# A change to a kernel

A Trainium2 kernel in Tile for eight cores. Each change is traced through the code before it is run; then its result is given, and at the end why.

## The inputs

From the reference program:

~~~python
kernel_name = 'mk_early_fusion_d1_tok_img768_r4_27a20b'
~~~

The reference program's inputs, by name, type and shape, before any split over the cores:

~~~text
x: bfloat16 [16, 3, 112, 112]
txt: bfloat16 [16, 128, 192]
L0_tok_W: bfloat16 [768, 192]
L0_tok_b: bfloat16 [192]
L0_tok_cls_token: bfloat16 [1, 1, 192]
L0_attn_w_qkv: bfloat16 [576, 192]
L0_attn_b_qkv: bfloat16 [576]
L0_attn_w_out: bfloat16 [192, 192]
L0_attn_b_out: bfloat16 [192]
L0_ffn_router_w: bfloat16 [8, 192]
L0_ffn_probe_w: bfloat16 [24, 192]
L0_ffn_router_emb: bfloat16 [8, 24]
L0_ffn_fatigue: bfloat16 [8]
L0_ffn_energy: bfloat16 [8]
L0_ffn_w_fast1: bfloat16 [8, 192, 768]
L0_ffn_w_slow1: bfloat16 [8, 192, 768]
L0_ffn_h_fast1: bfloat16 [8, 192, 768]
L0_ffn_m_gate1: bfloat16 [8]
L0_ffn_b1: bfloat16 [8, 768]
L0_ffn_w_fast2: bfloat16 [8, 768, 192]
L0_ffn_w_slow2: bfloat16 [8, 768, 192]
L0_ffn_h_fast2: bfloat16 [8, 768, 192]
L0_ffn_m_gate2: bfloat16 [8]
L0_ffn_b2: bfloat16 [8, 192]
~~~

## The kernel

This version passes the check below.

~~~python
from concourse import bass, mybir
from concourse.libnrt import PhysicalAddress
from concourse.masks import make_identity
from concourse.replica_groups import get_dma_mask_from_physical, logical_to_physical_core_id
F32 = mybir.dt.float32
BF = mybir.dt.bfloat16
FH = mybir.dt.float16
U32 = mybir.dt.uint32
I32 = mybir.dt.int32
ET = mybir.EngineType
AF = mybir.ActivationFunctionType
ALU = mybir.AluOpType
AX = mybir.AxisListType
ALL = ("core_a", "core_b", "hbm")
GROUPS = [list(range(8))]
E_DIM = 192
NH = 12
def input_shard_spec():
    spec = {"x": (ALL, None, None, None), "txt": (ALL, None, None)}
    for n in ("w_fast1", "w_slow1", "h_fast1", "w_fast2", "w_slow2", "h_fast2"):
        spec["L0_ffn_" + n] = (ALL, None, None)
    spec["L0_ffn_m_gate1"] = (ALL,)
    spec["L0_ffn_m_gate2"] = (ALL,)
    spec["L0_ffn_b1"] = (ALL, None)
    return spec
def kernel(tc, ins, outs):
    nc = tc.nc
    out = outs[0]
    V, S, P, T, SY = nc.vector, nc.scalar, nc.gpsimd, nc.tensor, nc.sync
    g = lambda n: ins["L0_ffn_" + n]
    KP = lambda a: 96 + a
    seg = lambda ap: ap.rearrange("p (s c) -> p s c", c=206)[:, :, 0:178]
    with (
        tc.sbuf_pool(name="sb", bufs=1) as sb,
        tc.sbuf_pool(name="hp", bufs=1) as hp,
    ):
        def ld(eng, shape, src, name):
            t = sb.tile(shape, BF, name=name)
            eng.dma_start(out=t[:], in_=src)
            return t
        tile = lambda shape, dt, name: sb.tile(shape, dt, name=name)
        xs = tile([48, 157, 16], BF, "xs")
        h0t = tile([128, 2, E_DIM], BF, "h0t")
        wtok = tile([48, 16, E_DIM], BF, "wtok")
        wqkv = tile([72, 8, E_DIM], BF, "wqkv")
        wout = tile([96, 2, E_DIM], BF, "wout")
        tokb = tile([1, E_DIM], BF, "tokb")
        clsv = tile([1, E_DIM], BF, "clsv")
        brow = tile([97, 576 + 192 + 16], BF, "brow")
        wf1, hf1, ws1 = [tile([97, 2, 768], BF, n) for n in ("wf1", "hf1", "ws1")]
        wf2, hf2, ws2 = [tile([128, 6, E_DIM], BF, n) for n in ("wf2", "hf2", "ws2")]
        rw = tile([8, E_DIM], BF, "rw")
        pw = tile([24, E_DIM], BF, "pw")
        emb = tile([8, 24], BF, "emb")
        b2 = tile([8, E_DIM], BF, "b2")
        mg = tile([128, 2], BF, "mg")
        mg32 = tile([128, 2], F32, "mg32")
        ident = tile([128, 128], FH, "ident")
        identb = tile([128, 128], BF, "identb")
        indp = tile([1, 128], BF, "indp")
        indc = tile([1, 128], BF, "indc")
        nhalf = tile([128, 3], F32, "nhalf")
        w1m = tile([128, 2, 768], BF, "w1m")
        w2m = tile([128, 6, E_DIM], BF, "w2m")
        w1all = tile([128, 8, 2, 768], BF, "w1all")
        w2all = tile([128, 8, 6, E_DIM], BF, "w2all")
        xT = tile([97, 2, 412], FH, "xT")
        x2T = tile([97, 2, 412], FH, "x2T")
        oT = tile([97, 2, 3, 128], FH, "oT")
        qT = tile([128, 3, 412], FH, "qT")
        kT = tile([128, 3, 412], FH, "kT")
        qa = tile([128, 3, 384], FH, "qa")
        wqT = tile([97, 2, 2, NH, 32], FH, "wqT")
        wvT = tile([97, 2, E_DIM], FH, "wvT")
        woT = tile([97, 2, E_DIM], FH, "woT")
        msp = tile([128, 3, 3, 4, 32], FH, "msp")
        vT = tile([128, 2, NH, 17], FH, "vT")
        vP = tile([128, 2, NH, 17], FH, "vP")
        PL = NH * 178 + 32
        pT02 = tile([128, 2, PL], FH, "pT02")
        pT1 = tile([128, PL], FH, "pT1")
        pv02 = pT02[:, :, 16 : PL - 16].rearrange("p i (h q) -> p h i q", h=NH)
        pv1 = pT1[:, 16 : PL - 16].rearrange("p (h q) -> p h q", h=NH)
        iot = tile([128, 3, 8], F32, "iot")
        iotf = tile([128, 768], FH, "iotf")
        ones = tile([128, 128], BF, "ones")
        tri = tile([128, 128], BF, "tri")
        x2b = tile([128, 3, 256], BF, "x2b")
        ysb2 = [tile([128, 2, 512], BF, f"yb{i}") for i in range(2)]
        ysort = tile([128, 2, 1080], BF, "ysort")
        evp = tile([128, 8, E_DIM], BF, "evp")
        evt = tile([128, 8, 2, E_DIM], BF, "evt")
        wr = tile([97, 2, 40], FH, "wr")
        xw = xs[:, 1:157, :].rearrange("p (i t) x -> p i (t x)", i=2)[:, :, 0:784].rearrange("p i (h w) -> p i h w", h=7)
        def ld(eng, t, src):
            eng.dma_start(out=t, in_=src)
        def loads():
            V.memset(xs[:, 0:1, :], 0.0)
            V.memset(xs[:, 50:79, :], 0.0)
            for s in range(2):
                ld(P, h0t[64 * s : 64 * s + 64, :, :], ins["txt"].rearrange("i (p s) e -> s p i e", s=2)[s])
            ld(S, wtok[:], ins["L0_tok_W"].rearrange("(p x) e -> p x e", p=48))
            for c in range(3):
                for i in range(2):
                    ld((SY, P if c == 2 else S)[i], xw[16 * c : 16 * c + 16, i],
                       ins["x"][i, c, :, :].rearrange("(hp py) w -> py hp w", py=16))
            ld(SY, wqkv[:], ins["L0_attn_w_qkv"].rearrange("(p t) e -> p t e", t=8))
            ld(SY, brow[96:97, 0:576], ins["L0_attn_b_qkv"][:].unsqueeze(0))
            for t, n in ((wf1, "w_fast1"), (hf1, "h_fast1"), (ws1, "w_slow1")):
                ld(SY, t[0:96, :, :], g(n)[0, :, :].rearrange("(p a) f -> p a f", a=2))
            ld(SY, wf1[96:97, 1, :], g("b1")[:, :])
            for t, n in ((wf2, "w_fast2"), (hf2, "h_fast2"), (ws2, "w_slow2")):
                ld(SY, t[:], g(n)[0, :, :].rearrange("(p m) c -> p m c", m=6))
            ld(SY, wout[:], ins["L0_attn_w_out"].rearrange("(p t) e -> p t e", t=2))
            ld(SY, brow[96:97, 576:768], ins["L0_attn_b_out"][:].unsqueeze(0))
            ld(SY, rw[:], g("router_w")[:, :])
            ld(SY, pw[:], g("probe_w")[:, :])
            ld(SY, emb[:], g("router_emb")[:, :])
            ld(SY, b2[:], g("b2")[:, :])
            ld(SY, brow[96:97, 768:776], g("energy")[:].unsqueeze(0))
            ld(SY, brow[96:97, 776:784], g("fatigue")[:].unsqueeze(0))
        def constants():
            make_identity(nc, ident[:])
            ld(P, tokb[:], ins["L0_tok_b"][:].unsqueeze(0))
            ld(P, clsv[:], ins["L0_tok_cls_token"][0, :, :])
            for i in range(2):
                ld(P, mg[:, i : i + 1], g(f"m_gate{i + 1}")[:].unsqueeze(0).to_broadcast([128, 1]))
            P.memset(nhalf[:], -0.5)
            P.memset(indp[:], 0.0)
            P.memset(indp[:, 1:50], 1.0)
            P.memset(indp[:, 79:128], 1.0)
            P.memset(indc[:], 0.0)
            P.memset(indc[:, 0:1], 1.0)
            P.memset(indc[:, 78:79], 1.0)
            P.memset(ones[:], 1.0)
            V.memset(msp[:], 0.0)
            V.tensor_copy(identb[:], ident[:])
            V.memset(wqT[:], 0.0)
            V.memset(wqT[96:97, 1, 1, :, 16:17], 1.0)
            V.memset(xT[96:97, :, :], 1.0)
            V.memset(kT[:, :, 178:206], 0.0)
            V.memset(qT[:, :, 178:206], 0.0)
        def constants2():
            P.memset(vT[:, :, :, 16:17], 1.0)
            P.memset(vP[:], 0.0)
            P.memset(vP[0:50, 0, :, 16:17], 1.0)
            P.memset(vP[64:128, 1, :, 16:17], 1.0)
            for p in (pT02[:, :, 0:16], pT02[:, :, PL - 16 : PL], pT1[:, 0:16], pT1[:, PL - 16 : PL]):
                P.memset(p, 1.0)
            P.iota(iot[:], pattern=[[0, 3], [1, 8]], base=0, channel_multiplier=0, allow_small_or_imprecise_dtypes=True)
            P.iota(iotf[:], pattern=[[1, 768]], base=1, channel_multiplier=0, allow_small_or_imprecise_dtypes=True)
            P.memset(w1m[96:128, 0, :], 0.0)
            P.memset(w1m[96:128, 1, :], 0.0)
            P.memset(t1[96:97, 1, :], 0.0)
            P.affine_select(out=tri[:], in_=ones[:], compare_op=ALU.is_ge, fill=0.0, base=0, pattern=[[1, 128]], channel_multiplier=-1)
        t1 = tile([97, 2, 768], BF, "t1")
        t2 = tile([128, 6, E_DIM], BF, "t2")
        fl = lambda t: t.rearrange("p m c -> p (m c)")
        def scale2():
            S.activation(fl(t2[:]), fl(ws2[:]), AF.Copy, scale=mg32[:, 1:2])
        def add1():
            V.tensor_tensor(out=fl(wf1[0:96]), in0=fl(wf1[0:96]), in1=fl(hf1[0:96]), op=ALU.add)
        def scale1():
            V.tensor_scalar(out=fl(t1[0:96]), in0=fl(ws1[0:96]), scalar1=mg32[0:96, 0:1], scalar2=None, op0=ALU.mult)
        def merge1(a):
            src = lambda t: t[0 : 96 + a, a, :].rearrange("p (k m) -> p m k", m=6)
            P.tensor_tensor(out=w1m[0 : 96 + a, a, :].rearrange("p (m k) -> p m k", m=6), in0=src(t1), in1=src(wf1), op=ALU.add)
        def add2():
            P.tensor_tensor(out=fl(wf2[:]), in0=fl(wf2[:]), in1=fl(hf2[:]), op=ALU.add)
        def spread():
            with tc.collective(replica_groups=GROUPS, shared_outs=[w1all[:], w2all[:]], sems=2) as cc:
                s1, s2 = cc.sems
                def cast(dst, src, sem):
                    return cc.remote_dma_broadcast_einops(
                        dst[:].rearrange("p r a f -> p r (a f)"), fl(src[:]), remote_sem=sem, repeat="R p f -> S p R f")
                i1 = cast(w1all, w1m, s1)
                late_memsets()
                P.tensor_tensor(out=fl(w2m[:]), in0=fl(wf2[:]), in1=fl(t2[:]), op=ALU.add)
                i2 = cast(w2all, w2m, s2)
                cc.wait_inc(s1, i1, acquire=[w1all[:]])
                cc.wait_inc(s2, i2, acquire=[w2all[:]])
        def late_memsets():
            P.memset(x2b[:, :, 96:128], 0.0)
            P.memset(x2b[:, :, 224:256], 0.0)
            P.memset(x2b[:, :, 224:225], 1.0)
            for i in range(2):
                P.memset(ysb2[i][:, :, 0:356], 0.0)
            P.memset(ysort[:, :, 712:768], 0.0)
            P.memset(x2T[96:97, :, :], 1.0)
            P.memset(oT[96:97, :, :, :], 1.0)
            P.memset(wr[96:97, :, :], 0.0)
        h0p = sb.tile([128, E_DIM], F32, name="h0p")
        h0 = [h0t[:, 0, :], h0p[:], h0t[:, 1, :]]
        def ln_stats(src, name):
            st = hp.tile([128, 6], F32, name=f"st{name}")
            V.bn_stats(out=st[:], in_=src)
            mv = hp.tile([128, 2], F32, name=f"mv{name}")
            V.bn_aggr(out=mv[:], in_=st[:])
            ve = hp.tile([128, 1], F32, name=f"ve{name}")
            V.tensor_scalar(out=ve[:], in0=mv[:, 1:2], scalar1=1e-5, scalar2=None, op0=ALU.add)
            rs = hp.tile([128, 1], F32, name=f"rs{name}")
            P.tensor_tensor(out=rs[:], in0=ve[:], in1=nhalf[:, 0:1], op=ALU.pow)
            return mv, rs
        def ln_norm(src, st, name):
            xn = hp.tile([128, E_DIM], FH, name=f"xn{name}")
            V.tensor_scalar(out=xn[:], in0=src, scalar1=st[0][:, 0:1], scalar2=st[1][:], op0=ALU.subtract, op1=ALU.mult)
            return xn
        with tc.psum_pool(name="psB", bufs=3) as psB:
            sct = lambda dt=F32, shape=None: psB.tile(shape or [128, 4, 256], dt, name="sc")
            po1 = psB.tile([128, 512], F32, name="po1", bufs=1)
            po02 = psB.tile([128, 2, 256], F32, name="po02", bufs=1)
            pe = po1[:, 0:E_DIM]
            def untranspose(pt, xn):
                for a in range(2):
                    T.transpose(pt[:, a, :], xn[:, 96 * a : 96 * a + 96], ident[:])
            with tc.manual_schedule(engines={ET.PE, ET.DVE, ET.Activation, ET.Pool, ET.SP}):
                loads()
                constants()
                for i in range(10):
                    T.matmul(po02[:].rearrange("p a f -> p (a f)"), lhsT=msp[:, 0, 0, :, :].rearrange("p j d -> p (j d)"),
                             rhs=msp[:].rearrange("p t g j d -> p (t g j d)")[:, 0:512], start=True, stop=True)
                sa = [ln_stats(h0[t], f"a{t}") for t in (0, 2)]
                xn0 = ln_norm(h0[0], sa[0], "a0")
                xn2 = ln_norm(h0[2], sa[1], "a2")
                for x in range(16):
                    T.matmul(pe, lhsT=xs[:, 0:128, x], rhs=wtok[:, x, :], start=(x == 0), stop=False)
                T.matmul(pe, lhsT=indp[:], rhs=tokb[:], start=False, stop=False)
                T.matmul(pe, lhsT=indc[:], rhs=clsv[:], start=False, stop=True)
                s1 = ln_stats(pe, "a1")
                S.copy(h0p[:], pe)
                add1()
                constants2()
                pval = po1[:, 256:257]
                T.matmul(pval, lhsT=indp[:], rhs=ones[0:1, 0:1], start=True, stop=False)
                T.matmul(pval, lhsT=indc[:], rhs=ones[0:1, 0:1], start=False, stop=True)
                pt0 = sct(FH, [96, 2, 128])
                untranspose(pt0, xn0)
                V.tensor_copy(xT[0:96, :, 0:128], pt0[:])
                pt2 = sct(FH, [96, 2, 128])
                untranspose(pt2, xn2)
                S.copy(xT[0:96, :, 256:384], pt2[:])
                pwq = sct(BF, [96, 2, 1024])
                for a in range(2):
                    for t in range(8):
                        T.transpose(pwq[:, a, 72 * t : 72 * t + 72], wqkv[:, t, 96 * a : 96 * a + 96], identb[0:72, 0:72])
                wsrc = lambda a, k: pwq[:, a, 0:576].rearrange("e (t p) -> e t p", p=72)[:, :, 24 * k : 24 * k + 24]
                wsrch = lambda a, k: wsrc(a, k).rearrange("e t (h y) -> e h y t", y=2)
                wdst = lambda a, k: wqT[0:96, a, k, :, 0:16].rearrange("e h (y t) -> e h y t", y=2)
                for a in range(2):
                    S.mul(wdst(a, 0), wsrch(a, 0), 0.25)
                S.mul(wqT[96:97, 1, 0, :, 0:16], brow[96:97, 0:192].rearrange("p (h d) -> p h d", h=NH), 0.25)
                xn1 = ln_norm(h0p[:], s1, "a1")
                for a in range(2):
                    V.tensor_copy(wdst(a, 1), wsrch(a, 1))
                V.tensor_copy(mg32[:], mg[:])
                V.tensor_copy(wqT[96:97, 1, 1, :, 0:16], brow[96:97, 192:384].rearrange("p (h d) -> p h d", h=NH))
                pt1 = sct(FH, [96, 2, 128])
                untranspose(pt1, xn1)
                S.copy(xT[0:96, :, 128:256], pt1[:])
                padv = hp.tile([128, 1], F32, name="padv")
                V.tensor_scalar(out=padv[:], in0=pval, scalar1=99.0, scalar2=-99.0, op0=ALU.mult, op1=ALU.add)
                V.tensor_scalar(out=iot[:, 1, :], in0=iot[:, 1, :], scalar1=padv[:], scalar2=None, op0=ALU.add)
                def project(gq):
                    for qk in (1, 0):
                        pp = sct(F32, [128, 1024])
                        for a in range(2):
                            T.matmul(pp[:, 0:356], lhsT=wqT[0 : KP(a), a, qk, 4 * gq : 4 * gq + 4, :], rhs=seg(xT[0 : KP(a), a, :]), start=(a == 0), stop=(a == 1))
                        (V.tensor_copy if gq + qk == 0 else S.copy)(seg((qT, kT)[qk][:, gq, :]), pp[:, 0:356].rearrange("p (s c) -> p s c", s=2))
                def values():
                    pv = sct()
                    for t in range(3):
                        for a in range(2):
                            T.matmul(pv[:, t, 0:192], lhsT=xT[0 : KP(a), a, 128 * t : 128 * t + 128], rhs=wvT[0 : KP(a), a, :], start=(a == 0), stop=(a == 1))
                    pvv = pv[:, :, 0:192].rearrange("p t (h d) -> p t h d", h=NH)
                    S.copy(vT[:, :, :, 0:16], pvv[:, 0:3:2])
                    S.copy(vP[0:50, 0, :, 0:16], pvv[0:50, 1])
                    S.copy(vP[64:128, 1, :, 0:16], pvv[64:128, 1])
                    V.memset(vP[64:78, 1, :, :], 0.0)
                def scores(ps, kind, gq, jp, lhs, rhs, w):
                    for i in range(2):
                        for jj in range(2):
                            j = 2 * jp + jj
                            if kind == "T":
                                c0, m, off, slot = 256 * i, 128, 0, i
                            else:
                                c0, m, off, slot = 128 + 64 * i, 64, 64 * i, 0
                            T.matmul(ps[off : off + m, 2 * jj + slot, 0:178],
                                     lhsT=lhs[32 * j : 32 * j + 32, gq, c0 : c0 + m],
                                     rhs=rhs[32 * j : 32 * j + 32, gq, 206 * i : 206 * i + 178],
                                     start=True, stop=True, tile_position=(32 * j, off))
                def maxes(gq, kind, jp):
                    ps = sct()
                    scores(ps, kind, gq, jp, qT, kT, 0)
                    js = slice(2 * jp, 2 * jp + 2)
                    pv = ps[:].rearrange("p (j t) c -> p j t c", j=2)
                    if kind == "T":
                        V.tensor_reduce(out=msp[:, 0::2, gq, js, 16].rearrange("p t j -> p j t"), in_=pv[:, :, :, 0:178], axis=AX.X, op=ALU.max, negate=True)
                    else:
                        V.tensor_reduce(out=msp[:, 1, gq, js, 16], in_=pv[:, :, 0, 0:178], axis=AX.X, op=ALU.max, negate=True)
                def fold(gq):
                    pm = sct(F32, [128, 1024])
                    T.matmul(pm[:, 0:384], lhsT=ident[:], rhs=qT[:, gq, 0:384], start=True, stop=False)
                    for t in range(3):
                        T.matmul(pm[:, 128 * t : 128 * t + 128], lhsT=msp[:, t, gq, :, :].rearrange("p j d -> p (j d)"), rhs=ident[:], start=False, stop=(t == 2))
                    S.copy(qa[:, gq, :], pm[:, 0:384])
                def exps(gq, kind, jp):
                    ps = sct()
                    scores(ps, kind, gq, jp, kT, qa, 1)
                    pv = ps[:].rearrange("p (j t) c -> p j t c", j=2)
                    h = 4 * gq + 2 * jp
                    if kind == "T":
                        S.activation(pv02[:, h : h + 2, :, :], pv[:, :, :, 0:178], AF.Exp)
                    else:
                        S.activation(pv1[:, h : h + 2, :], pv[:, :, 0, 0:178], AF.Exp)
                def av(gq, ts):
                    for t in ts:
                        for h in range(4 * gq, 4 * gq + 4):
                            hs = slice(17 * h, 17 * h + 17)
                            c0 = 16 + h * 178
                            if t != 1:
                                i = t // 2
                                c0 += 50 * i
                                T.matmul(po02[:, i, hs], lhsT=pT02[:, i, c0 : c0 + 128], rhs=vT[:, i, h, :], start=True, stop=False)
                                T.matmul(po02[:, i, hs], lhsT=pT1[:, c0 : c0 + 128], rhs=vP[:, i, h, :], start=False, stop=True)
                            else:
                                av1(h, 1)
                                if h % 4 < 3 or h == NH - 1:
                                    av1(h, 0)
                                if h % 4 == 0 and h:
                                    av1(h - 1, 0)
                def av1(h, i):
                    hs = slice(17 * h, 17 * h + 17)
                    c1 = 16 + h * 178 + (128 if i == 0 else -14)
                    o_ = po1[64 * i : 64 * i + 64, hs]
                    T.matmul(o_, lhsT=pT02[:, i, c1 : c1 + 64], rhs=vT[:, i, h, :], start=True, stop=False)
                    T.matmul(o_, lhsT=pT1[:, c1 : c1 + 64], rhs=vP[:, i, h, :], start=False, stop=True)
                units = [("T", 0), ("T", 1), ("P", 0), ("P", 1)]
                scale1()
                project(0)
                merge1(0)
                merge1(1)
                for a in range(2):
                    S.copy(wvT[0:96, a, :].rearrange("e (p t) -> e p t", t=8), wsrc(a, 2).rearrange("e t p -> e p t"))
                S.copy(wvT[96:97, 1, :], brow[96:97, 384:576])
                for n, u in enumerate(units):
                    maxes(0, *u)
                    if n == 0:
                        project(1)
                    if n == 2:
                        scale2()
                add2()
                spread()
                for gq in range(2):
                    for n, u in enumerate(units):
                        maxes(gq + 1, *u)
                        if n == 0:
                            fold(gq)
                        else:
                            exps(gq, *units[n - 1])
                        if gq == 0 and n == 1:
                            project(2)
                        if gq == 0 and n == 2:
                            values()
                    exps(gq, *units[3])
                av(0, (0, 2, 1))
                fold(2)
                av(1, (0, 2))
                exps(2, *units[0])
                exps(2, *units[1])
                av(1, (1,))
                exps(2, *units[2])
                exps(2, *units[3])
                pw_ = sct(BF, [96, 2, 1024])
                for t in range(2):
                    for a in range(2):
                        T.transpose(pw_[:, t, 96 * a : 96 * a + 96], wout[:, t, 96 * a : 96 * a + 96], identb[0:96, 0:96])
                for t in range(2):
                    V.tensor_copy(woT[0:96, :, t::2], pw_[:, t, 0:192].rearrange("p (a f) -> p a f", a=2))
                V.tensor_copy(woT[96:97, 1, :], brow[96:97, 576:768])
                sq = hp.tile([8, 24], F32, name="sq")
                nsq = hp.tile([8, 2], F32, name="nsq")
                V.tensor_tensor(out=sq[:], in0=emb[:], in1=emb[:], op=ALU.mult)
                V.tensor_reduce(out=nsq[:, 0:1], in_=sq[:], axis=AX.X, op=ALU.add)
                V.tensor_scalar(out=nsq[:, 1:2], in0=nsq[:, 0:1], scalar1=1e-24, scalar2=None, op0=ALU.max)
                rn = hp.tile([8, 1], F32, name="rn")
                P.tensor_tensor(out=rn[:], in0=nsq[:, 1:2], in1=nhalf[0:8, 0:1], op=ALU.pow)
                ef = hp.tile([97, 8], F32, name="ef")
                V.tensor_tensor(out=ef[96:97, :], in0=brow[96:97, 768:776], in1=brow[96:97, 776:784], op=ALU.subtract)
                V.tensor_scalar(out=wr[96:97, 1, 0:8], in0=ef[96:97, :], scalar1=0.1, scalar2=None, op0=ALU.mult)
                gn = hp.tile([8, 1], F32, name="gn")
                V.tensor_tensor(out=gn[:], in0=nsq[:, 0:1], in1=rn[:], op=ALU.mult)
                V.tensor_scalar(out=gn[:], in0=gn[:], scalar1=0.02 / E_DIM, scalar2=0.02 / E_DIM, op0=ALU.mult, op1=ALU.add)
                rwb = hp.tile([8, E_DIM], FH, name="rwb")
                V.tensor_scalar(out=rwb[:], in0=rw[:], scalar1=gn[:], scalar2=None, op0=ALU.add)
                embu = hp.tile([8, 24], FH, name="embu")
                V.tensor_scalar(out=embu[:], in0=emb[:], scalar1=rn[:], scalar2=0.02, op0=ALU.mult, op1=ALU.mult)
                pr_ = sct(FH, [96, 2048])
                T.transpose(pr_[0:24, 0:8], embu[:], ident[0:8, 0:8])
                for a in range(2):
                    T.transpose(pr_[:, 16 + 8 * a : 24 + 8 * a], rwb[:, 96 * a : 96 * a + 96], ident[0:8, 0:8])
                ebT = hp.tile([24, 8], FH, name="ebT")
                V.tensor_copy(ebT[:], pr_[0:24, 0:8])
                V.tensor_copy(wr[0:96, :, 0:8], pr_[:, 16:32].rearrange("p (a f) -> p a f", a=2))
                av(2, (0, 2, 1))
                pal = sct(F32, [96, 4, 256])
                ppt = sct(BF, [96, 2048])
                for a in range(2):
                    T.matmul(pal[:, 2 * a, 0:8], lhsT=pw[:, 96 * a : 96 * a + 96], rhs=ebT[:], start=True, stop=True)
                    T.transpose(ppt[:, 24 * a : 24 * a + 24], pw[:, 96 * a : 96 * a + 96], identb[0:24, 0:24])
                S.copy(wr[0:96, :, 8:16], pal[:, 0:3:2, 0:8])
                S.copy(wr[0:96, :, 16:40], ppt[:, 0:48].rearrange("p (a f) -> p a f", a=2))
                pos = [po02[:, 0, 0:204], po1[:, 0:204], po02[:, 1, 0:204]]
                pos = [p.rearrange("p (h d) -> p h d", h=NH) for p in pos]
                acc = sb.tile([128, 3, E_DIM], F32, name="acc")
                ons = [hp.tile([128, NH, 16], FH, name=f"on{t}") for t in range(3)]
                rcs = [hp.tile([128, NH, 1], F32, name=f"rc{t}") for t in range(3)]
                st2 = [None] * 3
                def stage1a(t):
                    V.reciprocal(out=rcs[t][:], in_=pos[t][:, :, 16:17])
                def stage1b(t):
                    V.tensor_tensor(out=ons[t][:], in0=pos[t][:, :, 0:16], in1=rcs[t][:].to_broadcast([128, NH, 16]), op=ALU.mult)
                    pt = sct(FH, [96, 2, 128])
                    untranspose(pt, ons[t][:].rearrange("p h d -> p (h d)"))
                    S.copy(oT[0:96, :, t, :], pt[:])
                def stage2(t):
                    pj = sct(F32, [128, 1024])[:, 0:E_DIM]
                    for a in range(2):
                        T.matmul(pj, lhsT=oT[0 : KP(a), a, t, :], rhs=woT[0 : KP(a), a, :], start=(a == 0), stop=(a == 1))
                    V.tensor_tensor(out=acc[:, t, :], in0=pj, in1=h0[t], op=ALU.add)
                    st2[t] = ln_stats(acc[:, t, :], f"b{t}")
                prs = {}
                def stage3(t):
                    xn = ln_norm(acc[:, t, :], st2[t], f"b{t}")
                    P.tensor_copy(x2b[:, t, :].rearrange("p (a c) -> p a c", a=2)[:, :, 0:96], xn[:].rearrange("p (c a) -> p a c", a=2))
                    pt = sct(FH, [96, 2, 128])
                    untranspose(pt, xn)
                    S.copy(x2T[0:96, :, 128 * t : 128 * t + 128], pt[:])
                ns = hp.tile([128, 3], F32, name="ns")
                ni = hp.tile([128, 3], F32, name="ni")
                lg = hp.tile([128, 3, 8], F32, name="lg")
                mx = hp.tile([128, 3, 8], F32, name="mx")
                mi = hp.tile([128, 3, 8], U32, name="mi")
                pq = hp.tile([128, 3, 24], F32, name="pq")
                def stage4(t):
                    pr = prs[t] = po1[:, 256 + 64 * t : 256 + 64 * t + 40]
                    for a in range(2):
                        T.matmul(pr, lhsT=x2T[0 : KP(a), a, 128 * t : 128 * t + 128], rhs=wr[0 : KP(a), a, :], start=(a == 0), stop=(a == 1))
                    S.activation(pq[:, t, :], pr[:, 16:40], AF.Square, accum_out=ns[:, t : t + 1])
                def stage5(t):
                    V.tensor_scalar(out=ns[:, t : t + 1], in0=ns[:, t : t + 1], scalar1=1e-24, scalar2=None, op0=ALU.max)
                    P.tensor_tensor(out=ni[:, t : t + 1], in0=ns[:, t : t + 1], in1=nhalf[:, 0:1], op=ALU.pow)
                def stage6(t):
                    V.tensor_scalar(out=lg[:, t, :], in0=prs[t][:, 8:16], scalar1=ni[:, t : t + 1], scalar2=None, op0=ALU.mult)
                    V.tensor_tensor(out=lg[:, t, :], in0=prs[t][:, 0:8], in1=lg[:, t, :], op=ALU.add)
                def stage7(t):
                    V.max(out=mx[:, t, :], in_=lg[:, t, :])
                    V.max_index(out=mi[:, t, :], in_max=mx[:, t, :], in_values=lg[:, t, :])
                stage1a(0)
                stage1a(2)
                stage1b(0)
                stage1b(2)
                stage1a(1)
                stage2(0)
                stage1b(1)
                stage2(2)
                stage3(0)
                stage2(1)
                stage3(2)
                stage4(0)
                stage3(1)
                stage4(2)
                stage5(0)
                stage4(1)
                stage5(2)
                stage6(0)
                stage5(1)
                stage6(2)
                stage7(0)
                stage7(2)
                stage6(1)
                stage7(1)
                mm = hp.tile([128, 3, 2, 2, 8], BF, name="mm")
                iob = iot[:].unsqueeze(2).to_broadcast([128, 3, 2, 8])
                mib = mi[:, :, 0:2].unsqueeze(3).to_broadcast([128, 3, 2, 8])
                V.tensor_tensor(out=mm[:, :, :, 0, :], in0=iob, in1=mib, op=ALU.is_equal)
                V.tensor_tensor(out=mm[:, :, :, 1, :], in0=iob, in1=mib, op=ALU.is_gt)
                pcnt = po02[:].rearrange("p a f -> p (a f)")
                ptot = pcnt[:, 0:16].rearrange("p (k e) -> p k e", k=2)
                prk = pcnt[:, 256:280].rearrange("p (k e) -> p k e", k=3)
                for t in range(3):
                    for j in range(2):
                        T.matmul(ptot, lhsT=ones[:], rhs=mm[:, t, j, :, :], start=(t + j == 0), stop=(t + j == 3))
                for t in range(3):
                    seq = [(tri, t, j) for j in range(2)] + [(ones, u, j) for u in range(t) for j in range(2)]
                    for n, (w, u, j) in enumerate(seq):
                        T.matmul(prk[:, t, :], lhsT=w[:], rhs=mm[:, u, j, 0, :], start=(n == 0), stop=(n == len(seq) - 1))
                cnt = hp.tile([1, 16], I32, name="cnt")
                msum = hp.tile([128, 3, 8], F32, name="msum")
                V.tensor_tensor(out=msum[:], in0=mm[:, :, 0, 0, :], in1=mm[:, :, 1, 0, :], op=ALU.add)
                V.tensor_scalar(out=cnt[:, 0:8], in0=ptot[0:1, 0, :], scalar1=1.0, scalar2=None, op0=ALU.max)
                V.tensor_copy(cnt[:, 8:16], ptot[0:1, 1, :])
                rk = sb.tile([128, 3, 8], F32, name="rk")
                V.tensor_tensor(out=rk[:], in0=prk, in1=msum[:], op=ALU.mult)
                offs = sb.tile([128, 1, 8], F32, name="offs")
                V.tensor_copy(offs[:], ptot[:, 1:2, :])
        why = "counts are clamped to 1..356 and offsets to 0..712 by construction"
        NMAX = 356
        gs = [sb.tile([128, 3, NMAX], BF, name=f"gs{i}") for i in range(3)]
        xg = [sb.tile([128, 2, 512], BF, name=f"xg{i}") for i in range(3)]
        hr = [sb.tile([128, 2, 512], BF, name=f"hr{i}") for i in range(3)]
        hx = [sb.tile([128, 6, 512], BF, name=f"hx{i}") for i in range(2)]
        gp = sb.tile([128, 3, 2, 768], FH, name="gp")
        gpa = sb.tile([128, 3, 768], FH, name="gpa")
        gpT = sb.tile([128, 6, 384], FH, name="gpT")
        with tc.psum_pool(name="psD", bufs=4) as psD:
            sh = lambda ap, eng, e: ap.shape_from_register(eng.shape_register(e))
            def onehot(e):
                for t in range(3):
                    V.tensor_scalar(out=gs[e % 3][:, t, :], in0=iotf[:, 0:NMAX], scalar1=rk[:, t, e : e + 1], scalar2=None, op0=ALU.is_equal)
            def gather(e):
                px = psD.tile([128, 2, 512], F32, name="pp")
                for a in range(2):
                    for t in range(3):
                        T.matmul(sh(px[:, a, 0:NMAX], T, e), lhsT=x2b[:, t, 128 * a : 128 * a + 128], rhs=sh(gs[e % 3][:, t, :], T, e), start=(t == 0), stop=(t == 2))
                S.activation(sh(xg[e % 3][:, :, 0:NMAX], S, e), sh(px[:, :, 0:NMAX], S, e), AF.Copy)
            def fc1(e, mps):
                for mp in mps:
                    ph = psD.tile([128, 2, 512], F32, name="pp")
                    for mi_ in range(2):
                        m = 2 * mp + mi_
                        for a in range(2):
                            T.matmul(sh(ph[:, mi_, 0:NMAX], T, e), lhsT=w1all[:, e, a, 128 * m : 128 * m + 128], rhs=sh(xg[e % 3][:, a, 0:NMAX], T, e), start=(a == 0), stop=(a == 1))
                    r = hr[mp]
                    if e < 5 and mp > 0:
                        S.activation(sh(r[:, :, 0:NMAX], S, e), sh(ph[:, :, 0:NMAX], S, e), AF.Relu)
                    else:
                        V.tensor_scalar(out=sh(r[:, :, 0:NMAX], V, e), in0=sh(ph[:, :, 0:NMAX], V, e), scalar1=0.0, scalar2=None, op0=ALU.max)
                    S.activation(sh(hx[e % 2][:, 2 * mp : 2 * mp + 2, 0:NMAX], S, e), sh(r[:, :, 0:NMAX], S, e), AF.Square)
            def fc2(e):
                py = psD.tile([128, 2, 512], F32, name="pp")
                for a in range(2):
                    for m in range(6):
                        T.matmul(sh(py[:, a, 0:NMAX], T, e), lhsT=w2all[:, e, m, 64 * a : 64 * a + 128], rhs=sh(hx[e % 2][:, m, 0:NMAX], T, e), start=(m == 0), stop=(m == 5))
                if e < 4:
                    S.activation(sh(ysb2[e % 2][:, :, 0:NMAX], S, e), sh(py[:, :, 0:NMAX], S, e), AF.Copy)
                else:
                    V.tensor_scalar(out=sh(ysb2[e % 2][:, :, 0:NMAX], V, e), in0=sh(py[:, :, 0:NMAX], V, e), scalar1=1.0, scalar2=None, op0=ALU.mult)
                (V if e == 7 else P).tensor_copy(ysort[:, :, bass.ds(orr[e], NMAX)], ysb2[e % 2][:, :, 0:NMAX])
            def scat(k):
                pt = psD.tile([128, 2, 1024], FH, name="pp")
                for t in range(3):
                    T.transpose(pt[:, 0, 128 * t : 128 * t + 128], gpa[:, t, 128 * k : 128 * k + 128], ident[:])
                S.copy(gpT[:, k, :], pt[:, 0, 0:384])
            def load_counts(et, eng, dims):
                _, nr = nc.values_load_multi_w_load_instructions(cnt[0:1, 0:8], engines=[et], min_val=1, max_val=NMAX, skip_runtime_bounds_check_because=why)
                for e in range(0, 8, 4):
                    eng.move_shape([eng.shape_register(e + i) for i in range(4)], [[(1, nr[e + i])] + dims for i in range(4)])
            slot = sb.tile([128, 3, 2], F32, name="slot")
            g12 = sb.tile([128, 3, 2, 1], F32, name="g12")
            gT = sb.tile([8, 3, 128], BF, name="gT")
            def slots():
                rko = hp.tile([128, 3, 1, 8], F32, name="rko")
                V.tensor_tensor(out=rko[:, :, 0, :], in0=rk[:], in1=offs[:].to_broadcast([128, 3, 8]), op=ALU.add)
                rks = hp.tile([128, 3, 2, 8], F32, name="rks")
                V.tensor_tensor(out=rks[:], in0=mm[:, :, :, 0, :], in1=rko[:].to_broadcast([128, 3, 2, 8]), op=ALU.mult)
                d = hp.tile([128, 3, 1], F32, name="d")
                V.tensor_tensor(out=d[:], in0=mx[:, :, 1:2], in1=mx[:, :, 0:1], op=ALU.subtract)
                V.tensor_reduce(out=slot[:], in_=rks[:], axis=AX.X, op=ALU.add)
                ex = hp.tile([128, 3, 1], F32, name="ex")
                S.activation(ex[:], d[:], AF.Exp)
                return ex
            def gating(ex):
                d = hp.tile([128, 3, 1], F32, name="d1")
                V.tensor_scalar(out=d[:], in0=ex[:], scalar1=1.0, scalar2=None, op0=ALU.add)
                V.reciprocal(out=g12[:, :, 0, :], in_=d[:])
                V.tensor_tensor(out=g12[:, :, 1, :], in0=g12[:, :, 0, :], in1=ex[:], op=ALU.mult)
            def bias_gates():
                gm = hp.tile([128, 3, 2, 8], F32, name="gm")
                V.tensor_tensor(out=gm[:], in0=mm[:, :, :, 0, :], in1=g12[:].to_broadcast([128, 3, 2, 8]), op=ALU.mult)
                gb = hp.tile([128, 3, 8], BF, name="gb")
                V.tensor_tensor(out=gb[:], in0=gm[:, :, 0, :], in1=gm[:, :, 1, :], op=ALU.add)
                return gb
            def bias_transpose(gb):
                pg = psD.tile([8, 3, 128], BF, name="pp")
                for t in range(3):
                    T.transpose(pg[:, t, :], gb[:, t, :], identb[:])
                S.copy(gT[:], pg[:])
            def weights(t):
                for j in range(2):
                    V.tensor_scalar(out=gp[:, t, j, :], in0=iotf[:], scalar1=slot[:, t, j : j + 1], scalar2=g12[:, t, j, :], op0=ALU.is_equal, op1=ALU.mult)
                P.tensor_tensor(out=gpa[:, t, :], in0=gp[:, t, 0, :], in1=gp[:, t, 1, :], op=ALU.add)
            with tc.manual_schedule(engines={ET.PE, ET.DVE, ET.Activation}):
                load_counts(ET.PE, T, [])
                load_counts(ET.Activation, S, [(512, 2)])
                onehot(0)
                gather(0)
                onehot(1)
                load_counts(ET.DVE, V, [(512, 2)])
                _, orr = nc.values_load_multi_w_load_instructions(cnt[0:1, 8:16], engines=[ET.Pool, ET.DVE], min_val=0, max_val=712, skip_runtime_bounds_check_because=why)
                gather(1)
                onehot(2)
                for e in range(8):
                    fc1(e, (0, 1, 2))
                    if e < 6:
                        gather(e + 2)
                    if e > 0:
                        fc2(e - 1)
                    if e < 5:
                        onehot(e + 3)
                    if e == 0:
                        ex = slots()
                    if e == 1:
                        gating(ex)
                    if 1 < e < 5:
                        weights(e - 2)
                    if e == 4:
                        gb = bias_gates()
                    if e == 5:
                        bias_transpose(gb)
                    if e > 4:
                        scat(2 * (e - 5))
                        scat(2 * (e - 5) + 1)
                fc2(7)
            yk = sb.tile([128, 6, E_DIM], BF, name="yk")
            pa = [psD.tile([128, 2, 512], F32, name="pp") for i in range(2)]
            po = [pa[0][:, 0, 0:192], pa[0][:, 1, 0:192], pa[1][:, 0, 0:192]]
            with tc.manual_schedule(engines={ET.PE, ET.DVE, ET.Activation}):
                for t in range(3):
                    T.matmul(po[t], lhsT=gT[:, t, :], rhs=b2[:], start=True, stop=False)
                def untr(k2):
                    pt = psD.tile([128, 2, 1024], BF, name="pp")
                    for j in range(2):
                        ks = slice(128 * (2 * k2 + j), 128 * (2 * k2 + j) + 128)
                        T.transpose(pt[:, 0, 192 * j : 192 * j + 128], ysort[:, 0, ks], identb[:])
                        T.transpose(pt[:, 0, 192 * j + 128 : 192 * j + 192], ysort[64:128, 1, ks], identb[64:128, 64:128])
                    (V.tensor_copy if k2 == 1 else S.copy)(yk[:, 2 * k2 : 2 * k2 + 2, :], pt[:, 0, 0:384])
                def accum(k):
                    for t in (1, 0, 2):
                        T.matmul(po[t], lhsT=gpT[:, k, 128 * t : 128 * t + 128], rhs=yk[:, k, :], start=False, stop=(k == 5))
                untr(0)
                untr(1)
                accum(0)
                accum(1)
                untr(2)
                for k in range(2, 6):
                    accum(k)
                ysb = [sb.tile([128, E_DIM], BF, name=f"ysb{t}") for t in range(3)]
                for t in (1, 0, 2):
                    V.tensor_tensor(out=ysb[t][:], in0=po[t], in1=acc[:, t, :], op=ALU.add)
        with tc.collective(replica_groups=GROUPS, shared_outs=[evp[:], evt[:]], sems=3) as cc:
            ov = out.rearrange("(r i) n c -> i n r c", i=2)
            of = out.rearrange("(r i) n c -> i r (n c)", i=2)
            for arm in tc.SwitchCoreId([ET.Pool, ET.SP, ET.Activation], n=128):
                rank = arm.logical % 8
                phys = [logical_to_physical_core_id(arm.logical - rank + r) for r in range(8)]
                dst = PhysicalAddress.from_phys(phys[0])
                to = dict(pid=dst.pnc, routing_id=dst.rid, dma_engine_mask=get_dma_mask_from_physical(phys[rank], phys[0]))
                cc.remote_dma(evp[:, rank, :], ysb[1][:], remote_sem=cc.sems[0], **to)
                for i in range(2):
                    for s in range(2):
                        cc.remote_dma(evt[64 * i : 64 * i + 64, rank, s, :], ysb[2 * i][64 * s : 64 * s + 64, :], remote_sem=cc.sems[1 + i], **to)
                if rank == 0:
                    total = sum(get_dma_mask_from_physical(phys[r], phys[0]).bit_count() for r in range(8))
                    cc.wait_inc(cc.sems[0], total, acquire=[evp[:]])
                    SY.dma_start(out=ov[0, 0:50], in_=evp[0:50, :, :])
                    S.dma_start(out=ov[1, 0:50], in_=evp[78:128, :, :])
                    for i, eng in ((0, SY), (1, S)):
                        cc.wait_inc(cc.sems[1 + i], 2 * total, acquire=[evt[64 * i : 64 * i + 64]])
                        eng.dma_start(out=of[i, :, 50 * E_DIM : 178 * E_DIM].rearrange("r (p f) -> p r f", f=2 * E_DIM),
                                      in_=evt[64 * i : 64 * i + 64, :, :, :].rearrange("p r s c -> p r (s c)"))
~~~

## The check

Each version is built for the chip and then run in the instruction-level simulator with its race detector on. The run must end, and the outputs must be finite and agree with the reference within bounds. A version can fail by a data race, a semaphore race, a deadlock, NaN or inf, wrong values, a read of memory that it has not written, or a refusal by the build. The simulator fills memory that was never written with NaN and refuses most reads of bytes that still belong to an earlier tile. Tile gives a tile its slot at its first write; tiles of one tag take their slots in the order in which the code first writes them, while other ready work may be reordered; a deadlock over slots is found when the kernel is built.

## Change 1, to the kernel above

~~~diff
--- before.py
+++ after.py
@@ -265,38 +265,37 @@
                         pp = sct(F32, [128, 1024])
                         for a in range(2):
                             T.matmul(pp[:, 0:356], lhsT=wqT[0 : KP(a), a, qk, 4 * gq : 4 * gq + 4, :], rhs=seg(xT[0 : KP(a), a, :]), start=(a == 0), stop=(a == 1))
-                        (V.tensor_copy if gq + qk == 0 else S.copy)(seg((qT, kT)[qk][:, gq, :]), pp[:, 0:356].rearrange("p (s c) -> p s c", s=2))
+                        (V.tensor_copy if gq == 2 or gq + qk == 0 else S.copy)(seg((qT, kT)[qk][:, gq, :]), pp[:, 0:356].rearrange("p (s c) -> p s c", s=2))
                 def values():
                     pv = sct()
                     for t in range(3):
                         for a in range(2):
                             T.matmul(pv[:, t, 0:192], lhsT=xT[0 : KP(a), a, 128 * t : 128 * t + 128], rhs=wvT[0 : KP(a), a, :], start=(a == 0), stop=(a == 1))
                     pvv = pv[:, :, 0:192].rearrange("p t (h d) -> p t h d", h=NH)
-                    S.copy(vT[:, :, :, 0:16], pvv[:, 0:3:2])
-                    S.copy(vP[0:50, 0, :, 0:16], pvv[0:50, 1])
-                    S.copy(vP[64:128, 1, :, 0:16], pvv[64:128, 1])
+                    V.tensor_copy(vT[:, :, :, 0:16], pvv[:, 0:3:2])
+                    V.tensor_copy(vP[0:50, 0, :, 0:16], pvv[0:50, 1])
+                    V.tensor_copy(vP[64:128, 1, :, 0:16], pvv[64:128, 1])
                     V.memset(vP[64:78, 1, :, :], 0.0)
-                def scores(ps, kind, gq, jp, lhs, rhs, w):
+                def scores(ps, kind, gq, jp, lhs, rhs):
                     for i in range(2):
-                        for jj in range(2):
-                            j = 2 * jp + jj
+                        for n in range(4 if kind == "P" else 2):
                             if kind == "T":
-                                c0, m, off, slot = 256 * i, 128, 0, i
+                                j, c0, m, off, slot = 2 * jp + n, 256 * i, 128, 0, 2 * n + i
                             else:
-                                c0, m, off, slot = 128 + 64 * i, 64, 64 * i, 0
-                            T.matmul(ps[off : off + m, 2 * jj + slot, 0:178],
+                                j = 2 * (n % 2) + n // 2
+                                c0, m, off, slot = 128 + 64 * i, 64, 64 * i, j
+                            T.matmul(ps[off : off + m, slot, 0:178],
                                      lhsT=lhs[32 * j : 32 * j + 32, gq, c0 : c0 + m],
                                      rhs=rhs[32 * j : 32 * j + 32, gq, 206 * i : 206 * i + 178],
                                      start=True, stop=True, tile_position=(32 * j, off))
                 def maxes(gq, kind, jp):
                     ps = sct()
-                    scores(ps, kind, gq, jp, qT, kT, 0)
-                    js = slice(2 * jp, 2 * jp + 2)
-                    pv = ps[:].rearrange("p (j t) c -> p j t c", j=2)
+                    scores(ps, kind, gq, jp, qT, kT)
                     if kind == "T":
-                        V.tensor_reduce(out=msp[:, 0::2, gq, js, 16].rearrange("p t j -> p j t"), in_=pv[:, :, :, 0:178], axis=AX.X, op=ALU.max, negate=True)
+                        V.tensor_reduce(out=msp[:, 0::2, gq, 2 * jp : 2 * jp + 2, 16].rearrange("p t j -> p j t"),
+                                        in_=ps[:].rearrange("p (j t) c -> p j t c", j=2)[:, :, :, 0:178], axis=AX.X, op=ALU.max, negate=True)
                     else:
-                        V.tensor_reduce(out=msp[:, 1, gq, js, 16], in_=pv[:, :, 0, 0:178], axis=AX.X, op=ALU.max, negate=True)
+                        V.tensor_reduce(out=msp[:, 1, gq, :, 16], in_=ps[:, :, 0:178], axis=AX.X, op=ALU.max, negate=True)
                 def fold(gq):
                     pm = sct(F32, [128, 1024])
                     T.matmul(pm[:, 0:384], lhsT=ident[:], rhs=qT[:, gq, 0:384], start=True, stop=False)
@@ -305,13 +304,12 @@
                     S.copy(qa[:, gq, :], pm[:, 0:384])
                 def exps(gq, kind, jp):
                     ps = sct()
-                    scores(ps, kind, gq, jp, kT, qa, 1)
-                    pv = ps[:].rearrange("p (j t) c -> p j t c", j=2)
-                    h = 4 * gq + 2 * jp
+                    scores(ps, kind, gq, jp, kT, qa)
                     if kind == "T":
-                        S.activation(pv02[:, h : h + 2, :, :], pv[:, :, :, 0:178], AF.Exp)
+                        h = 4 * gq + 2 * jp
+                        S.activation(pv02[:, h : h + 2, :, :], ps[:].rearrange("p (j t) c -> p j t c", j=2)[:, :, :, 0:178], AF.Exp)
                     else:
-                        S.activation(pv1[:, h : h + 2, :], pv[:, :, 0, 0:178], AF.Exp)
+                        S.activation(pv1[:, 4 * gq : 4 * gq + 4, :], ps[:, :, 0:178], AF.Exp)
                 def av(gq, ts):
                     for t in ts:
                         for h in range(4 * gq, 4 * gq + 4):
@@ -334,7 +332,7 @@
                     o_ = po1[64 * i : 64 * i + 64, hs]
                     T.matmul(o_, lhsT=pT02[:, i, c1 : c1 + 64], rhs=vT[:, i, h, :], start=True, stop=False)
                     T.matmul(o_, lhsT=pT1[:, c1 : c1 + 64], rhs=vP[:, i, h, :], start=False, stop=True)
-                units = [("T", 0), ("T", 1), ("P", 0), ("P", 1)]
+                units = [("T", 0), ("T", 1), ("P", 0)]
                 scale1()
                 project(0)
                 merge1(0)
@@ -346,7 +344,7 @@
                     maxes(0, *u)
                     if n == 0:
                         project(1)
-                    if n == 2:
+                    if n == 1:
                         scale2()
                 add2()
                 spread()
@@ -361,15 +359,13 @@
                             project(2)
                         if gq == 0 and n == 2:
                             values()
-                    exps(gq, *units[3])
-                av(0, (0, 2, 1))
+                    exps(gq, *units[2])
                 fold(2)
-                av(1, (0, 2))
                 exps(2, *units[0])
                 exps(2, *units[1])
-                av(1, (1,))
+                av(0, (0, 2, 1))
                 exps(2, *units[2])
-                exps(2, *units[3])
+                av(1, (0, 2, 1))
                 pw_ = sct(BF, [96, 2, 1024])
                 for t in range(2):
                     for a in range(2):
@@ -479,6 +475,8 @@
                 stage7(2)
                 stage6(1)
                 stage7(1)
+                P.memset(evp[0:1, 0, 0:2], 0.0)
+                P.memset(evt[0:1, 0, 0, 0:2], 0.0)
                 mm = hp.tile([128, 3, 2, 2, 8], BF, name="mm")
                 iob = iot[:].unsqueeze(2).to_broadcast([128, 3, 2, 8])
                 mib = mi[:, :, 0:2].unsqueeze(3).to_broadcast([128, 3, 2, 8])
~~~

### Trace

1. The diff, hunk by hunk.
 - `project`: the copies for `gq == 2` move from ScalarE to VectorE (PSUM tag "sc" to `qT`/`kT`).
 - `values`: three PSUM-to-SBUF copies move from ScalarE to VectorE (`vT`, `vP`).
 - `scores`: the `w` argument goes. "T" keeps its slots under new names; "P" now loops `n` over four heads, with `slot = j` in one "sc" tile.
 - `maxes`, `exps`: the "P" reduce and Exp take all four slots, with outputs `msp[:, 1, gq, :, 16]` and `pv1[:, 4 * gq : 4 * gq + 4, :]`.
 - `units` loses `("P", 1)`; `scale2()` moves to `n == 1`; the last `exps` is `units[2]`; `av(0)` and `av(1)` move later.
 - Two Pool memsets touch corners of `evp` and `evt` before the routing masks.

2. `project`: for gq = 2 both qk = 1 and qk = 0 use `V.tensor_copy`, with one PSUM input `pp[:, 0:356]` and a matching FH output in SBUF. VectorE may read PSUM with one tensor input. `seg` skips columns 178..205, whose zeros come from the memsets in `constants`. Tile makes the waits, so this closes.

3. `values`: the shapes are [128,2,12,16], [50,12,16] and [64,12,16] on both sides. The 1.0 in column 16 comes from `constants2`. `V.memset(vP[64:78, 1, :, :], 0.0)` follows the third copy on the same engine and overlaps it; Tile tracks that write after write. The final content is as before.

4. "T" scores. For jp = 0, i = 0: n = 0 gives j = 0, slot 0; n = 1 gives j = 1, slot 2. For i = 1: slots 1 and 3. A [128,4,256] F32 tile is 4096 bytes a partition, so slots 0 and 1 lie in its first 2 KiB bank and slots 2 and 3 in its second. Row tile 32*0 writes only the first bank and row tile 32*1 only the second. This equals the old `2 * jj + slot`.

5. "P" scores, i = 0, off = 0, m = 64:
 - n = 0: j = 2*0 + 0 = 0, slot 0, first bank, row tile 0.
 - n = 1: j = 2*1 + 0 = 2, slot 2, second bank, row tile 64.
 - n = 2: j = 0 + 1 = 1, slot 1, first bank, row tile 32.
 - n = 3: j = 2 + 1 = 3, slot 3, second bank, row tile 96.
 For i = 1 the same occurs on partitions 64..127, with `tile_position=(32 * j, 64)`.
 The four heads fill each slot once, and the data layout is sound.

6. Can the matmuls for j = 0 and j = 1 be in flight together? Both write the first bank on partitions 0..63, the same two quadrants, at columns 0..177 and 256..433. They use disjoint row groups of the array, `lhs[0:32]` and `lhs[32:64]`. The Trainium skill's PSUM page says that different row tiles may not access one bank at once, that software must synchronise them, and that two such TensorE writes into one bank × quadrant raise a collision, with error 1004 at four or more fp32 columns. Disjoint columns do not help. Here the width is 178.

7. Does queue order close it? The matmul page on TensorE says MATMULs start and complete in program order, but those on different row groups run concurrently, with starts about 4 ns apart. A 178-column stream lasts about 74 ns at 2.4 GHz. The matmul for j = 2 sits between, but it uses a third row group and another bank, so it does not hold j = 1 back. The interleave parts neighbours in issue; it does not separate the two row tiles in time. Order of start is not exclusion from the bank.

8. Does Tile add a wait? It gives two TensorE instructions queue order only, which is not enough across row tiles. No semaphore wait or reader stands between n = 0 and n = 2 inside `scores`: the only operations in the loop are the four matmuls. The old code kept this apart: `2 * jj + slot` with "P" slot 0 gave jj = 0 the first bank and jj = 1 the second, each used by one row tile per "sc" tile. So the bank conflict stands, first at `maxes(0, "P", 0)`, and again in every "P" call of `maxes` and `exps`.

9. The `has_written` bits: each score matmul is `start=True, stop=True`, so clearing a bank's bits loses no partial sum. No value fault comes from sharing the bank in that way.

10. Readers: `msp[:, 1, gq, :, 16]` is [128,4] and the reduce over `ps[:, :, 0:178]` gives [128,4]. The Exp writes [128,4,178], matching four heads of `pv1`. Slots 0..3 are all written on partitions 0..127 by i = 0 and 1, so there is no unwritten read.

11. `units` loops: in the gq loop, n = 1 calls `exps` for unit 0, n = 2 for unit 1, and unit 2 comes after. `project(2)` falls at n = 1 of gq = 0, before `maxes(2)`; `values()` at n = 2 precedes every `av`. `scale2()` still precedes `spread()`, which reads `t2`, and `mg32` is written earlier.

12. `av` order: `av(0)` now follows `exps(2, *units[1])`. For h = 3 the i = 0 window spans columns 678..741, past 728 into head 4, but `av1(3, 0)` is still held until h = 4. `av(1)` holds h = 7 until `av(2)`. Every exp read comes earlier in the code. The three "sc" slots are each freed by their readers in program order, so no cycle shows.

13. `evp`, `evt`: one BF pair of each is written by Pool, legal in SBUF. Both are `shared_outs` of the later collective and the memsets precede it in the code. The collective's internal readiness lines are not printed, so nothing is concluded against them; all the bytes are later overwritten by remote writes.

14. Weighing: data, shapes and orders hold elsewhere. The one fault is two row tiles streaming into one PSUM bank × quadrant with nothing to separate them, met at the first "P" unit on every core. The forecast is a PSUM bank conflict reported as a race. The remaining doubt is whether the detector counts TensorE against itself when another bank's matmul is interleaved.

Verdict before the run: it fails with a data race (chance of passing: 30 in 100).

### Result

The version failed with a data race.

~~~text
concourse.bass_interp.WorkerRaceCondition: Worker process crashed during simulation: 1 (exit code 1), 2 (exit code 1), 3 (exit code 1), 4 (exit code 1), 5 (exit code 1), 6 (exit code 1), 7 (exit code 1), 8 (exit code 1)
Worker 1 raised bass_rust.PsumBankConflict: PSUM bank conflict (core 0): PE WRITE(sc_365) and the earlier PE WRITE(sc_365) both use PSUM bank 6, partitions 0-31, and nothing orders them: the earlier instruction is PE instruction #138 and engine PE is only synchronized with PE instructions through #124. PSUM collision: two Tensor Engine matmuls from different row tiles (stationary operands at SBUF partitions 0 and 32, tiling mode 32x64) write the same PSUM bank quadrant (partitions 0-63 and 0-63) without ordering. The PE array runs different row tiles of one tiling mode concurrently; on trn2 th [cut]
Prior Instruction I-366 :  PE Matmult wait:S[DVE_88]>=32 out=[dt.float32@sc_365_set:[[1024, 64], [1, 178]]] in=[dt.float16@kT_133_set:[[1236, 32], [1, 178]], dt.float16@qT_132_set+128:[[1236, 32], [1, 64]]] start_tensor_calc=True stop_tensor_calc=True tile_size=(32, 64) tile_position=(0, 0) ldweights=False  layer=timed_kernel
Current Instruction I-368 :  PE Matmult out=[dt.float32@sc_365_set+256:[[1024, 64], [1, 178]]] in=[dt.float16@kT_133_set+39552:[[1236, 32], [1, 178]], dt.float16@qT_132_set+39680:[[1236, 32], [1, 64]]] start_tensor_calc=True stop_tensor_calc=True tile_size=(32, 64) tile_position=(32, 0) ldweights=False  layer=timed_kernel
Prior Instruction Traceback:
File "kernel.py", line 344, in kernel
maxes(0, *u)
File "kernel.py", line 293, in maxes
scores(ps, kind, gq, jp, qT, kT)
File "kernel.py", line 287, in scores
T.matmul(ps[off : off + m, slot, 0:178],
~~~

## Trying a fix

Steps 6 to 8 found it: PE #138 and I-368, stationary operands at partitions 0 and 32, write bank 6 of `sc_365`, synchronised only through #124. Four row tiles over two banks need an ordering edge between pairs. One byte-overlapping copy supplies it while keeping the four-head reduce and Exp.

~~~diff
--- before.py
+++ after.py
@@ -278,6 +278,8 @@
                     V.memset(vP[64:78, 1, :, :], 0.0)
                 def scores(ps, kind, gq, jp, lhs, rhs):
-                    for i in range(2):
-                        for n in range(4 if kind == "P" else 2):
+                    for n in range(4 if kind == "P" else 2):
+                        if n == 2:
+                            V.tensor_copy(ps[:, 1::2, 0:1], ps[:, 0::2, 0:1])
+                        for i in range(2):
                             if kind == "T":
                                 j, c0, m, off, slot = 2 * jp + n, 256 * i, 128, 0, 2 * n + i
~~~

The copy reads what heads 0 and 2 wrote on all 128 partitions, so it waits for those matmuls. It writes column 0 of slots 1 and 3, which heads 1 and 3 overwrite, so they wait for it. Every "P" call gets this edge, and VectorE keeps program order, so no cycle appears. No PSUM is added. The remaining risk is a fault hidden behind the first, perhaps around the `evp` memsets or a moved `av`. Chance of passing: 86 in 100.

The patched version passed the check.

The run confirms that ordering the two pairs of heads clears the report; the patched version was not run on a chip. The patch cures the fault in both callers of `scores` and keeps the four-head reduce and Exp. It gives up overlap between the pairs: heads 1 and 3 wait for all four earlier matmuls, and "P" calls of `exps` now also wait on VectorE. The moved `av` calls and memsets passed only together.

## Why change 1 failed

The deciding rule is on the Trainium skill's PSUM page: software must keep different row tiles from writing one bank quadrant together. Before the change, `2 * jj + slot` with "P" slot 0 gave each of a call's two heads its own bank, and the reader freed the tile before another pair used it. A chip would be harmed too: the page gives error 1004, measured at four or more fp32 columns per matmul, and this write has 178 (this kernel on a chip: not run).

The trace in hindsight. Steps 5 to 8 decided it. Step 13 has a false line: "all the bytes are later overwritten by remote writes". Every arm sends to `PhysicalAddress.from_phys(phys[0])`, so this holds on the rank 0 core alone; on the other seven the memset pairs stay, and the code has no reader for them there. Step 14's doubt, whether TensorE is checked against itself across an interleaved matmul, is settled: it is. The patched version passes with all four heads still in one tile, so sharing the bank was a fault only for want of an ordering edge.

To carry over. When a change packs more row-tiled matmuls into one PSUM tile, work out the bank, quadrants, row tile and tiling mode of each write; two row tiles of one tiling mode may share a bank quadrant only with real ordering between them, which neither disjoint columns nor a matmul to another bank supplies.
